# First layer norm moved into the per-tile loop with single-tile statistics, and the Scalar and Vector engines' work in the graph loop reordered

A Trainium2 kernel in raw Bass, reviewed for correctness before it was run.

## The reference

~~~python
import numpy as np
import jax
import jax.numpy as jnp
def _softmax(x, axis=-1):
    return jax.nn.softmax(x, axis=axis)
def _gelu(x):
    return jax.nn.gelu(x, approximate=True)
def _silu(x):
    return jax.nn.silu(x)
def _sigmoid(x):
    return jax.nn.sigmoid(x)
def _layernorm(x, axis=-1, eps=1e-05):
    m = jnp.mean(x, axis=axis, keepdims=True)
    v = jnp.var(x, axis=axis, keepdims=True)
    return (x - m) / jnp.sqrt(v + eps)
def _scatter_add(tgt, idx, src, axis=0):
    return tgt.at[idx].add(src)
def _segment_sum(src, seg, n):
    return jax.ops.segment_sum(src, seg, n)
kernel_name = 'mk_gnn_ffn_d1_gnn_r8_1ee2d4'
def setup_inputs(seed: int=0):
    np.random.seed(seed)
    _w = jnp.asarray
    def _rec_inputs():
        import jax
        import jax.numpy as jnp
        _gk = jax.random.key(seed)
        x = -0.0002117 + 1 * jax.random.normal(jax.random.fold_in(_gk, 1), (1250, 512), jnp.float32)
        _s = jax.random.randint(jax.random.fold_in(_gk, 2), (20000,), 0, 1250, jnp.int32)
        _d = jax.random.randint(jax.random.fold_in(_gk, 3), (20000,), 0, 1250, jnp.int32)
        _loop = jnp.arange(1250, dtype=jnp.int32)
        src = jnp.concatenate([_s, _d, _loop])
        dst = jnp.concatenate([_d, _s, _loop])
        _o = jnp.argsort(dst, stable=True)
        src = src[_o]
        dst = dst[_o]
        return (x, src, dst)
    x, src, dst = _rec_inputs()
    def _L0_gnn_setup():
        import jax, jax.numpy as jnp
        import numpy as np
        N = 6250
        IN_CH = 512
        OUT_CH = 512
        DEG = 32
        E = N * DEG
        key = jax.random.key(seed)
        kx, kwc, kwn, kb, ke = jax.random.split(key, 5)
        x = jax.random.normal(kx, (N, IN_CH), dtype=jnp.float32)
        bound = 1.0 / np.sqrt(IN_CH)
        wc = jax.random.uniform(kwc, (IN_CH, OUT_CH), minval=-bound, maxval=bound, dtype=jnp.float32)
        wn = jax.random.uniform(kwn, (IN_CH, OUT_CH), minval=-bound, maxval=bound, dtype=jnp.float32)
        bias = jax.random.uniform(kb, (OUT_CH,), minval=-bound, maxval=bound, dtype=jnp.float32)
        src = jnp.repeat(jnp.arange(N, dtype=jnp.int64), DEG)
        dst = jax.random.randint(ke, (E,), 0, N, dtype=jnp.int64)
        edge_index = jnp.stack([src, dst], axis=0)
        return {'x': x, 'wc': wc, 'wn': wn, 'bias': bias, 'edge_index': edge_index}
    _L0_gnn_all = _L0_gnn_setup()
    _L0_gnn_in = {k: v for k, v in _L0_gnn_all.items() if k in ('wc', 'wn', 'bias')}
    del _L0_gnn_all
    def _L0_ffn_setup():
        import jax, jax.numpy as jnp
        import numpy as np
        B, S, H, E, F = (4, 256, 512, 8, 512)
        key = jax.random.key(seed)
        k = jax.random.split(key, 7)
        x = jax.random.normal(k[0], (B, S, H), dtype=jnp.float32)
        Wr = jax.random.normal(k[1], (H, E), dtype=jnp.float32) / np.sqrt(H)
        br = jnp.zeros((E,), dtype=jnp.float32)
        W1 = jax.random.normal(k[2], (E, H, F), dtype=jnp.float32) / np.sqrt(H)
        b1 = jnp.zeros((E, F), dtype=jnp.float32)
        W2 = jax.random.normal(k[3], (E, F, H), dtype=jnp.float32) / np.sqrt(F)
        b2 = jnp.zeros((E, H), dtype=jnp.float32)
        return {'x': x, 'Wr': Wr, 'br': br, 'W1': W1, 'b1': b1, 'W2': W2, 'b2': b2}
    _L0_ffn_all = _L0_ffn_setup()
    _L0_ffn_in = {k: v for k, v in _L0_ffn_all.items() if k in ('Wr', 'br', 'W1', 'b1', 'W2', 'b2')}
    del _L0_ffn_all
    return {'x': x, 'src': src, 'dst': dst, 'L0_gnn_wc': _L0_gnn_in['wc'], 'L0_gnn_wn': _L0_gnn_in['wn'], 'L0_gnn_bias': _L0_gnn_in['bias'], 'L0_ffn_Wr': _L0_ffn_in['Wr'], 'L0_ffn_br': _L0_ffn_in['br'], 'L0_ffn_W1': _L0_ffn_in['W1'], 'L0_ffn_b1': _L0_ffn_in['b1'], 'L0_ffn_W2': _L0_ffn_in['W2'], 'L0_ffn_b2': _L0_ffn_in['b2']}
def reference(x, src, dst, L0_gnn_wc, L0_gnn_wn, L0_gnn_bias, L0_ffn_Wr, L0_ffn_br, L0_ffn_W1, L0_ffn_b1, L0_ffn_W2, L0_ffn_b2):
    import jax
    import jax.numpy as jnp
    def _L0_gnn_ref(x, wc, wn, bias, edge_index):
        import jax, jax.numpy as jnp
        import numpy as np
        N = 6250
        IN_CH = 512
        OUT_CH = 512
        DEG = 32
        E = N * DEG
        alpha = x @ wc
        beta = x @ wn
        src, dst = (edge_index[0], edge_index[1])
        sums = jax.ops.segment_sum(beta[dst], src, num_segments=x.shape[0])
        counts = jax.ops.segment_sum(jnp.ones_like(src, dtype=beta.dtype), src, num_segments=x.shape[0])
        gamma = sums / counts[:, None]
        return alpha + gamma + bias
    def _L0_ffn_ref(x, Wr, br, W1, b1, W2, b2):
        import jax, jax.numpy as jnp
        import numpy as np
        B, S, H, E, F = (4, 256, 512, 8, 512)
        b, s, h = x.shape
        xt = x.reshape(-1, h)
        logits = xt @ Wr + br
        probs = jax.nn.softmax(logits, axis=-1)
        G = jnp.max(probs, axis=-1)
        idx = jnp.argmax(probs, axis=-1)
        h1 = jax.nn.relu(jnp.einsum('nh,ehf->nef', xt, W1) + b1)
        eo = jnp.einsum('nef,efh->neh', h1, W2) + b2
        Eout = jnp.take_along_axis(eo, idx[:, None, None], axis=1)[:, 0, :]
        y = G[:, None] * Eout
        return y.reshape(b, s, h)
    edge_index = jnp.stack([src, dst])
    x = x + _L0_gnn_ref(_layernorm(x, axis=-1), L0_gnn_wc, L0_gnn_wn, L0_gnn_bias, edge_index)
    x = x + _L0_ffn_ref(_layernorm(x, axis=-1)[None], L0_ffn_Wr, L0_ffn_br, L0_ffn_W1, L0_ffn_b1, L0_ffn_W2, L0_ffn_b2)[0]
    return x
_drawn_inputs = setup_inputs
def setup_inputs(seed=0):
    import zlib
    import numpy as np
    out = dict(_drawn_inputs(seed))
    spreads = {'L0_ffn_br': (0.0, 0.1), 'L0_ffn_b1': (0.0, 0.348), 'L0_ffn_b2': (0.0, 0.1)}
    factors = {}
    for name, (base, spread) in spreads.items():
        noise = np.random.default_rng([zlib.crc32(name.encode()), seed]).standard_normal(out[name].shape)
        drawn = base * np.exp(spread * noise) if base else spread * noise
        out[name] = jnp.asarray(drawn.astype(out[name].dtype))
    for name, factor in factors.items():
        out[name] = (out[name] * factor).astype(out[name].dtype)
    return out
~~~

## The kernel before

This version passed the check below.

Parts that the change does not touch are left out, as marked.

~~~python
import numpy as np
import concourse.bass as bass
from concourse import mybir
from contextlib import ExitStack
P = 128
H = 512
KC = H // P
N = 1250
E_EDGES = 41250
NEXP = 8
NT = -(-N // P)
LAST = N - (NT - 1) * P
NS = NT * P
ET = -(-E_EDGES // P)
TPC = 33
ETP = NT * TPC
GRP = 3
NG = TPC // GRP
SB = NT
MARGIN = 12
WIN = 28
WC = WIN * SB
QN = 32
QB = P // QN
QC = QN * SB
ROW = H + 2
TOKT = (N - NEXP) // P + NEXP
SLOTS = TOKT * P
PAD_SRC, PAD_DST = 16384, 8192
N_PAD_EDGES = ETP * P - E_EDGES
EPS = 1e-5
HB = NT // 2
TURN = 4
ROUNDS = -(-SB // TURN)
NPAY = 6
AHEAD = 4
ADJ_EXACT = 2048
ACT_TILES = [r for r in range(TPC) if (r + 1) * 16 // TPC > r * 16 // TPC]
BASE = [P * r // TPC - MARGIN for r in range(TPC)]
# ... lines 40 to 47 left out
OPEN = {}
CLOSE = {}
# ... lines 50 to 53 left out
T_ID = 0
T_TRI = T_ID + P
T_IOTA = T_TRI + P
T_BASE = T_IOTA + WC
T_VALID = T_BASE + ETP
T_PAD = T_VALID + NT
T_PAY = T_PAD + NT
T_KMOD = T_PAY + NT * NPAY
T_DIFF = T_KMOD + 1
T_COLS = T_DIFF + P
T_WIDE = HB * P
# ... lines 65 to 93 left out
def build(nc, x, src, dst, wc, wn, bias, Wr, br, W1, b1, W2, b2, tab, out):
    f32, bf16, f16, i32 = mybir.dt.float32, mybir.dt.bfloat16, mybir.dt.float16, mybir.dt.int32
    ALU, ACT, AX = mybir.AluOpType, mybir.ActivationFunctionType, mybir.AxisListType.X
    beta_rows = nc.dram_tensor("beta_rows", (NS, H), f32, kind="Internal").ap()
    node_rows = nc.dram_tensor("node_rows", (NS, ROW), f32, kind="Internal").ap()
    ctx = ExitStack()
    with ctx:
        def sb(name, shape, dt):
            return ctx.enter_context(nc.sbuf_tensor(name, shape, dt))
        def pb(name, shape, dt=f32):
            return ctx.enter_context(nc.psum_tensor(name, shape, dt))
        def sem(name):
            return ctx.enter_context(nc.semaphore(name))
        w1_sb = sb("w1_sb", [P, NEXP * KC * H], f32)
        w2_sb = sb("w2_sb", [P, NEXP * KC * H], f32)
        BP = 3 * NT * H
        beta = w2_sb[:, 0:BP // 2].bitcast(bf16).rearrange("p (a i n) -> p a i n", a=3, i=NT)
        OH = P + WC
# ... lines 112 to 125 left out
        X = xrow[:, :].rearrange("p (i c) -> p i c", i=NT)
# ... lines 127 to 142 left out
        trib = sb("trib", [P, P], bf16)
        onesb = sb("onesb", [P, P], bf16)
        onesf = sb("onesf", [P, P], f32)
        iota16 = sb("iota16", [P, WC], f16)
        raw = w1_sb[:, 0:2 * 3 * P].bitcast(i32).rearrange("p (a c) -> p a c", a=2)
        rawf = w1_sb[:, 6 * P:12 * P].rearrange("p (a c) -> p a c", a=2)
        lane = w1_sb[:, 12 * P:12 * P + ETP].bitcast(i32)
        block_i = w1_sb[:, 16 * P:16 * P + ETP].bitcast(i32)
        missed = w1_sb[:, 20 * P:20 * P + ETP]
        e0 = BP // 2 + TPC * OH // 2
        src_i = w2_sb[:, e0:e0 + ETP].bitcast(i32)
        dst_f, lane_f, key = (w2_sb[:, e0 + k * ETP:e0 + (k + 1) * ETP] for k in (1, 2, 3))
        b2_sb = w2_sb[0:NEXP, e0 + 4 * ETP:e0 + 4 * ETP + H]
        assert e0 + 4 * ETP + H <= NEXP * KC * H
        lane_half = sb("lane_half", [P, ETP], f32)
        stats = sb("stats", [P, NT, 6], f32)
        mv = sb("mv", [P, NT, 2], f32)
        std = sb("std", [P, NT], f32)
        rstd = sb("rstd", [P, NT], f32)
        taker = sb("taker", [P, 3], f32)
        eps = sb("eps", [P, 1], f32)
        zero_col = sb("zero_col", [P, 1], f32)
        bank_sums = sb("bank_sums", [P, NT * QB], f32)
        checks = sb("checks", [P, 2], f32)
        flag_f = sb("flag_f", [P, 1], f32)
        flag_i = sb("flag_i", [P, 1], i32)
        count = sb("count", [P, 1], f32)
        rcount = sb("rcount", [P, 1], f32)
        stat2 = sb("stat2", [P, 6], f32)
        mv2 = sb("mv2", [P, 2], f32)
        std2 = sb("std2", [P, 1], f32)
        gather_col = sb("gather_col", [P, 1], i32)
        wr_sb = sb("wr_sb", [P, KC, NEXP], f32)
        br_b = sb("br_b", [P, NEXP], f32)
        b1_rows = sb("b1_rows", [NEXP * KC, P], f32)
        b1T = sb("b1T", [P, NEXP * KC], f32)
        b2_rest = part[0:NEXP, :]
        b2_part = sb("b2_part", [NEXP, 3, H], bf16)
        b2_stack = sb("b2_stack", [P, H], bf16)
# ... lines 182 to 206 left out
        slot_tile, slot_lane = sb("slot_tile", [P, NT], i32), sb("slot_lane", [P, NT], i32)
        slot_tile_f, slot_lane_f = sb("slot_tile_f", [P, NT], f32), sb("slot_lane_f", [P, NT], f32)
        tile_hot = carve(NT * TOKT).rearrange("p (i j) -> p i j", i=NT)
        sent = carve(NT * NPAY * TOKT // 2).bitcast(bf16).rearrange("p (i v j) -> p i v j", i=NT, v=NPAY)
        got = carve(NPAY * TOKT).rearrange("p (v j) -> p v j", v=NPAY)
        node_f, out_f = sb("node_f", [P, TOKT], f32), sb("out_f", [P, TOKT], f32)
        node_i, out_i = sb("node_i", [P, TOKT], i32), sb("out_i", [P, TOKT], i32)
        gate_s = sb("gate_s", [P, TOKT], f32)
        bankA = [pb(f"bankA{q}", [P, H]) for q in range(QB)]
        bankT = pb("bankT", [P, H])
        bankB = pb("bankB", [P, H])
        bankC = pb("bankC", [P, H])
        bankR = pb("bankR", [P, H])
        names = """edges_loaded tables_loaded small_loaded wn_loaded wc_loaded w1_loaded w2_loaded
            pad_rows_zero edge_pads_set iota_ready consts_ready edges_float edges_turned edges_turned_out
            var_ready std_ready rstd_ready xn_ready bias_added xT_turned xT_ready beta_done beta_hi beta_rest
            beta_mid beta_kept alpha_done alpha_added hot_ready tiles_done bank_out turned turned_out
            sums_checked checks_summed flag_ready dve_pre dve_in act_pre
            took took_slow sums_done x1_ready x1_kept dve_fast dve_slow var2_ready std2_ready xn2_ready xn2_turned xT2_ready logits_done
            shift_ready exp_ready chosen ranked dve_route slots_ready experts_ready b1_ready pick_ready
            b1_turned b2_parts b2_stacked stairs_ready rows_kept rows_stored later_rows sent_ready at_slots nodes_ready diff_ready
            xs_ready xs_turned xs_out h_done h_out h_turned hT_ready y_done y_ready row_ready y_stored
            beta_whole beta_stored wide_loaded slow_lists col_ready got_rows wide_ready edge_summed slow_x1
            act_relu pool_pre b1col_ready dve_ffn""".split()
        S = {n: sem(n) for n in names}
        x_loaded = [sem(f"x_loaded{i}") for i in range(NT)]
        rows_got = [sem(f"rows_got{j}") for j in range(AHEAD)]
        def s(name):
            return S[name]
        w1v = w1_sb[:, :].rearrange("p (e k n) -> p e k n", e=NEXP, k=KC)
        w2v = w2_sb[:, :].rearrange("p (e k n) -> p e k n", e=NEXP, k=KC)
        block = ctx.enter_context(nc.Block())
        @block.sync
        def _(sp):
            sp.dma_start(X[:, 0, 0:H], x[0:P, :]).then_inc(x_loaded[0], 16)
            sp.wait_ge(s("edge_pads_set"), 1)
            for a, ids in enumerate((src, dst)):
# ... lines 244 to 254 left out
            for i in range(1, NT):
                n = P if i < NT - 1 else LAST
                if i == NT - 1:
                    sp.wait_ge(s("pad_rows_zero"), 1)
                sp.dma_start(X[0:n, i, 0:H], x[i * P:i * P + n, :]).then_inc(x_loaded[i], 16)
            sp.wait_ge(s("iota_ready"), 3)
            for e in range(NEXP):
                sp.dma_start(w1v[:, e], W1[e].rearrange("(k p) n -> p k n", p=P)).then_inc(s("w1_loaded"), 16)
            sp.wait_ge(s("flag_ready"), 1)
            slow = sp.value_load(flag_i[0:1, 0:1], min_val=0, max_val=1 << 30)
            def store_rows():
                with sp.Fori(0, NT) as i:
                    sp.wait_ge(s("x1_kept"), i + 1)
                    sp.wait_ge(s("rows_kept"), i + 1)
                    sp.dma_start(node_rows[bass.ds(i * P, P), :],
                                 X[:, bass.ds(i, 1), :].squeeze(1)).then_inc(s("rows_stored"), 16)
            with sp.If(slow == 0):
                store_rows()
# ... lines 273 to 286 left out
        def _(pool):
# ... lines 288 to 294 left out
            pool.memset(b2_stack[:, :], 0.0).then_inc(s("consts_ready"), 1)
            pool.dma_start(bias_b[:, :], bias.partition_broadcast(P)).then_inc(s("small_loaded"), 16)
            pool.dma_start(br_b[:, :], br.partition_broadcast(P)).then_inc(s("small_loaded"), 16)
            pool.dma_start(wr_sb[:, :, :], Wr.rearrange("(k p) n -> p k n", p=P)).then_inc(s("small_loaded"), 16)
            pool.dma_start(b1_rows[:, :], b1.rearrange("e (c p) -> (e c) p", p=P)).then_inc(s("small_loaded"), 16)
            pool.dma_start(b2_sb, b2).then_inc(s("small_loaded"), 16)
            def take_wait(took, col):
                pool.tensor_tensor(taker[:, col:col + 1], eps[:, :], eps[:, :], ALU.add).then_inc(took, 1)
            last_node, last_beta = pool.to_reg(N - 1), pool.to_reg(NS - 1)
            pool.wait_ge(s("small_loaded"), 80)
            with pool.Fori(0, NT) as i:
                pool.wait_ge(s("xn_ready"), i + 1)
                pool.tensor_tensor(X[:, bass.ds(i, 1), 0:H].squeeze(1), X[:, bass.ds(i, 1), 0:H].squeeze(1),
                                   bias_b[:, :], ALU.add).then_inc(s("bias_added"), 1)
            pool.wait_ge(s("b2_parts"), 3)
            pool.wait_ge(s("consts_ready"), 1)
# ... lines 311 to 316 left out
            with pool.Else():
                pool.wait_ge(s("beta_stored"), 16 * NT)
                pool.wait_ge(s("slow_lists"), 2)
                def gather(t, h):
# ... lines 321 to 325 left out
                    pool.indirect_dma_start(got_row, None, beta_rows,
                                            bass.IndirectOffsetOnAxis(ap=gather_col[:, :], axis=0),
                                            bounds_check=last_beta, oob_is_err=False).then_inc(s("got_rows"), 16)
                for h in range(2):
                    gather(0, h)
# ... lines 331 to 335 left out
            for j in range(TOKT):
                pool.indirect_dma_start(rows[:, j, :], None, node_rows,
                                        bass.IndirectOffsetOnAxis(ap=node_i[:, j:j + 1], axis=0),
                                        bounds_check=last_beta, oob_is_err=False
                                        ).then_inc(rows_got[j] if j < AHEAD else s("later_rows"), 16)
            def store_result(j):
                wait_for(pool, s("took"), j)
                pool.wait_ge(s("y_ready"), j + 1)
                take_wait(s("took"), 1)
                pool.indirect_dma_start(out, bass.IndirectOffsetOnAxis(ap=row_at[:, :], axis=0), y_out, None,
                                        bounds_check=last_node, oob_is_err=False).then_inc(s("y_stored"), 16)
            store_result(0)
            with pool.Fori(1, TOKT) as j:
                store_result(j)
        @block.scalar
        def _(act):
            def bank_evac(c, q):
                nc.scalar.activation(chunk[:, :, q * QN:(q + 1) * QN],
                                     bankA[q][:, 0:QC].rearrange("p (d s) -> p s d", s=SB), ACT.Copy,
                                     accum_out=bank_sums[:, bass.ds(c * QB + q, 1)]).then_inc(s("bank_out"), 1)
            def turned_evac(c, k):
                n = min(TURN, SB - k * TURN) * P
                act.wait_ge(s("turned"), c * ROUNDS + (k + 1))
                nc.scalar.copy(adj[:, bass.ds(c, 1), k * TURN * P:k * TURN * P + n].squeeze(1),
                               bankR[:, 0:n]).then_inc(s("turned_out"), 1)
            def stairs(i, g, first):
                if not first:
                    act.wait_ge(s("tiles_done"), i * NG + (g + 1 - NG))
                for r in range(g * GRP, (g + 1) * GRP):
                    if r in ACT_TILES:
                        last = nc.scalar.activation(ring[:, r, 0:P], iota16[:, 0:P], ACT.Sign, scale=-1.0,
                                                    bias=lane_half[:, bass.ds(i * TPC + r, 1)])
                last.then_inc(s("stairs_ready"), 1)
            act.wait_ge(s("consts_ready"), 1)
            act.wait_ge(s("var_ready"), 1)
            nc.scalar.activation(std[:, 0:1], mv[:, 0:1, 1], ACT.Sqrt, bias=eps[:, 0:1]).then_inc(s("std_ready"), 1)
            def body(i, first):
                if first:
                    act.wait_ge(s("xT_turned"), 1)
                    nc.scalar.copy(xT[:, :], bankT[:, :]).then_inc(s("xT_ready"), 1)
                    act.wait_ge(s("iota_ready"), 2)
                    for g in range(4):
                        stairs(i, g, first)
                else:
                    stairs(i, 0, first)
                    stairs(i, 1, first)
                    act.wait_ge(s("xT_turned"), i + 1)
                    act.wait_ge(s("alpha_done"), i)
                    nc.scalar.copy(xT[:, :], bankT[:, :]).then_inc(s("xT_ready"), 1)
                    act.wait_ge(s("tiles_done"), i * NG + (CLOSE[(-1, QB - 1)] // GRP + 1))
                    bank_evac(i - 1, QB - 1)
                    stairs(i, 2, first)
                    stairs(i, 3, first)
                act.wait_ge(s("beta_done"), i + 1)
                nc.scalar.copy(beta[:, 0, bass.ds(i, 1), :].squeeze(1), bankB[:, :]).then_inc(s("beta_hi"), 1)
                if not first:
                    turned_evac(i - 1, 0)
                stairs(i, 4, first)
                act.wait_ge(s("beta_rest"), i + 1)
                nc.scalar.copy(beta[:, 1, bass.ds(i, 1), :].squeeze(1), part[:, :]).then_inc(s("beta_mid"), 1)
                if not first:
                    turned_evac(i - 1, 1)
                stairs(i, 5, first)
                stairs(i, 6, first)
                if not first:
                    turned_evac(i - 1, 2)
                g = 7
                for q in range(QB - 1):
                    act.wait_ge(s("tiles_done"), i * NG + (CLOSE[(0, q)] // GRP + 1))
                    bank_evac(i, q)
                    for g in ((7, 8), (9,), (10,))[q]:
                        stairs(i, g, first)
                if first:
                    act.wait_ge(s("var_ready"), 2)
                    nc.scalar.activation(std[:, 1:], mv[:, 1:, 1], ACT.Sqrt, bias=eps[:, 0:1]).then_inc(s("std_ready"), 1)
            body(0, True)
            with act.Fori(1, NT) as i:
                body(i, False)
            act.wait_ge(s("tiles_done"), NT * NG)
            bank_evac(NT - 1, QB - 1)
            for k in range(ROUNDS):
                turned_evac(NT - 1, k)
            def second_norm(i):
                act.wait_ge(s("var2_ready"), i + 1)
                nc.scalar.activation(std2[:, :], mv2[:, 1:2], ACT.Sqrt, bias=eps[:, 0:1]).then_inc(s("std2_ready"), 1)
                nc.scalar.copy(X[:, bass.ds(i, 1), 0:H].squeeze(1), part[:, :]).then_inc(s("x1_kept"), 1)
                act.wait_ge(s("xn2_turned"), i + 1)
                wait_for(act, s("logits_done"), i)
                nc.scalar.copy(xT[:, :], bankT[:, :]).then_inc(s("xT2_ready"), 1)
            act.wait_ge(s("flag_ready"), 1)
            slow = act.value_load(flag_i[0:1, 0:1], min_val=0, max_val=1 << 30)
            with act.If(slow == 0):
                second_norm(0)
                with act.Fori(1, NT) as i:
                    second_norm(i)
            with act.Else():
                second_norm(0)
                with act.Fori(1, NT) as i:
                    second_norm(i)
            act.nop()
            act.wait_ge(s("shift_ready"), 1)
            nc.scalar.activation(expo[:, :, :], shifted[:, :, :], ACT.Exp).then_inc(s("exp_ready"), 1)
            def xs_evac(j):
                act.wait_ge(s("xs_turned"), j + 1)
                nc.scalar.copy(xT[:, :], bankT[:, :]).then_inc(s("xs_out"), 1)
            def relu(j):
                act.wait_ge(s("h_turned"), j + 1)
                act.wait_ge(s("b1col_ready"), j + 1)
                for c in range(KC):
                    last = nc.scalar.activation(hidT[:, c * P:(c + 1) * P], bankC[:, c * P:(c + 1) * P], ACT.Relu,
                                                bias=b1_col[:, c:c + 1])
                last.then_inc(s("hT_ready"), 1)
            xs_evac(0)
            with act.Fori(0, TOKT - 1) as j:
                xs_evac(j + 1)
                relu(j)
            relu(TOKT - 1)
        @block.vector
        def _(dve):
            V = nc.vector
            ch = Chain(dve, s("dve_pre"))
            V.memset(X[96:P, NT - 1, 0:H], 0.0).then_inc(s("pad_rows_zero"), 1)
            dve.wait_ge(x_loaded[0], 16)
            ch.link(V.bn_stats(stats[:, 0, :], X[:, 0, 0:H]))
            V.bn_aggr(mv[:, 0, :], stats[:, 0, :]).then_inc(s("var_ready"), 1)
            dve.wait_ge(s("tables_loaded"), 16)
            V.tensor_copy(iota16[:, :], tabs[:, T_IOTA:T_IOTA + WC])
            V.tensor_copy(trib[:, :], tabs[:, T_TRI:T_TRI + P])
            V.tensor_copy(pay[:, :, :], tabs[:, T_PAY:T_PAY + NT * NPAY].rearrange("p (i v) -> p i v", i=NT))
            V.tensor_copy(diff[:, :], tabs[:, T_DIFF:T_DIFF + P]).then_inc(s("iota_ready"), 1)
            dve.wait_ge(s("std_ready"), 1)
            V.reciprocal(rstd[:, 0:1], std[:, 0:1]).then_inc(s("rstd_ready"), 1)
            dve.wait_ge(s("rstd_ready"), 1)
            V.tensor_scalar(xn[:, :], X[:, 0, 0:H], mv[:, 0, 0:1], rstd[:, 0:1], ALU.subtract,
                            ALU.mult).then_inc(s("xn_ready"), 1)
            dve.wait_ge(s("edges_loaded"), 16 * 8)
            V.tensor_copy(rawf, raw).then_inc(s("edges_float"), 1)
            dve.wait_ge(s("edges_turned"), 1)
            ch.link(V.tensor_copy(src_i, bankA[0][:, 0:ETP]))
            V.tensor_copy(dst_f, bankA[1][:, 0:ETP]).then_inc(s("edges_turned_out"), 1)
            V.tensor_scalar(lane, src_i, P - 1, None, ALU.bitwise_and)
            ch.link(V.tensor_scalar(block_i, src_i, 7, None, ALU.arith_shift_right))
            V.tensor_copy(lane_f, lane)
            V.tensor_scalar(lane_half[:, :], lane, 0.5, None, ALU.add)
            dve.wait_ge(s("edges_turned_out"), 1)
            ch.link(V.scalar_tensor_tensor(key, dst_f, float(SB), block_i, ALU.mult, ALU.add))
            V.tensor_tensor(key, key, tabs[:, T_BASE:T_BASE + ETP], ALU.subtract).then_inc(s("iota_ready"), 1)
            dve.wait_ge(s("iota_ready"), 2)
            def checks_and_norms():
                ch.link(V.tensor_scalar(missed, key, float(WC), None, ALU.is_ge))
                ch.link(V.scalar_tensor_tensor(missed, key, 0.0, missed, ALU.is_lt, ALU.add))
                V.tensor_reduce(checks[:, 0:1], missed, AX, ALU.add).then_inc(s("iota_ready"), 1)
                for i in range(1, NT):
                    dve.wait_ge(x_loaded[i], 16)
                    last = V.bn_stats(stats[:, i, :], X[:, i, 0:H])
                ch.link(last)
                for i in range(1, NT):
                    last = V.bn_aggr(mv[:, i, :], stats[:, i, :])
                last.then_inc(s("var_ready"), 1)
            def norm(i):
                dve.wait_ge(s("xT_turned"), i)
                V.tensor_scalar(xn[:, :], X[:, bass.ds(i, 1), 0:H].squeeze(1), mv[:, bass.ds(i, 1), 0],
                                rstd[:, bass.ds(i, 1)], ALU.subtract, ALU.mult).then_inc(s("xn_ready"), 1)
            def body(i, first=False, final=False):
                for g in range(NG):
                    if first and g == 6:
                        checks_and_norms()
                    if g == 4 and not first and not final:
                        norm(i + 1)
                    if not first:
                        dve.wait_ge(s("tiles_done"), i * NG + (g + 1 - NG))
                    for r in range(g * GRP, (g + 1) * GRP):
                        if r not in ACT_TILES:
                            V.tensor_scalar(ring[:, r, 0:P], iota16[:, 0:P], lane_f[:, bass.ds(i * TPC + r, 1)], 0.5,
                                            ALU.is_le, ALU.subtract)
                        last = V.tensor_scalar(ring[:, r, P:OH], iota16[:, :], key[:, bass.ds(i * TPC + r, 1)],
                                               1.0 if r in ACT_TILES else 2.0, ALU.is_equal, ALU.mult)
                    last.then_inc(s("hot_ready"), 1)
                    if g == 8:
                        dve.wait_ge(s("beta_hi"), i + 1)
                        V.tensor_tensor(part[:, :], bankB[:, :], beta[:, 0, bass.ds(i, 1), :].squeeze(1),
                                        ALU.subtract).then_inc(s("beta_rest"), 1)
                    if g == 10:
                        dve.wait_ge(s("beta_mid"), i + 1)
                        V.tensor_tensor(beta[:, 2, bass.ds(i, 1), :].squeeze(1), part[:, :],
                                        beta[:, 1, bass.ds(i, 1), :].squeeze(1), ALU.subtract).then_inc(s("beta_kept"), 1)
                        dve.wait_ge(s("alpha_done"), i + 1)
                        dve.wait_ge(s("bias_added"), i + 1)
                        V.tensor_tensor(X[:, bass.ds(i, 1), 0:H].squeeze(1), X[:, bass.ds(i, 1), 0:H].squeeze(1),
                                        bankC[:, :], ALU.add).then_inc(s("alpha_added"), 1)
            body(0, first=True)
            dve.wait_ge(s("std_ready"), 2)
            V.reciprocal(rstd[:, 1:], std[:, 1:]).then_inc(s("rstd_ready"), 1)
            dve.wait_ge(s("rstd_ready"), 2)
            norm(1)
            with dve.Fori(1, NT - 1) as i:
                body(i)
            body(NT - 1, final=True)
            dve.wait_ge(s("small_loaded"), 80)
            V.tensor_copy(b2_part[:, 0, :], b2_sb).then_inc(s("b2_parts"), 1)
            dve.wait_ge(s("b2_parts"), 1)
            ch.link(V.tensor_tensor(b2_rest, b2_sb, b2_part[:, 0, :], ALU.subtract))
            V.tensor_copy(b2_part[:, 1, :], b2_rest).then_inc(s("b2_parts"), 1)
            dve.wait_ge(s("b2_parts"), 2)
            V.tensor_tensor(b2_part[:, 2, :], b2_rest, b2_part[:, 1, :], ALU.subtract).then_inc(s("b2_parts"), 1)
            dve.wait_ge(s("bank_out"), NT * QB)
            ch.link(V.tensor_reduce(count[:, :], bank_sums[:, :], AX, ALU.max))
            V.tensor_scalar(checks[:, 1:2], count[:, :], float(ADJ_EXACT), None, ALU.is_ge).then_inc(s("sums_checked"), 1)
            dve.wait_ge(s("checks_summed"), 1)
            ch.link(V.tensor_reduce(flag_f[:, :], bankB[:, 0:2], AX, ALU.add))
            V.tensor_scalar(flag_i[:, :], flag_f[:, :], float(N_PAD_EDGES), None, ALU.subtract).then_inc(s("flag_ready"), 1)
            dve.wait_ge(s("b1_turned"), 1)
            V.tensor_copy(b1T[:, :], bankC[:, 0:NEXP * KC]).then_inc(s("b1_ready"), 1)
            def second_norm(i, ch):
                ch.link(V.bn_stats(stat2[:, :], part[:, :]))
                V.tensor_copy(taker[:, 0:1], stat2[:, 0:1])
                V.bn_aggr(mv2[:, 0:2], stat2[:, :]).then_inc(s("var2_ready"), 1)
                dve.wait_ge(s("std2_ready"), i + 1)
                ch.link(V.reciprocal(mv2[:, 1:2], std2[:, :]))
                wait_for(dve, s("xn2_turned"), i)
                V.tensor_scalar(xn[:, :], part[:, :], mv2[:, 0:1], mv2[:, 1:2], ALU.subtract, ALU.mult).then_inc(s("xn2_ready"), 1)
                V.tensor_copy(X[:, bass.ds(i, 1), H:H + 2].squeeze(1), mv2[:, :]).then_inc(s("rows_kept"), 1)
            dve.wait_ge(s("flag_ready"), 1)
            slow = dve.value_load(flag_i[0:1, 0:1], min_val=0, max_val=1 << 30)
            with dve.If(slow == 0):
                def graph_out(i, par):
# ... lines 562 to 566 left out
                    wait_for(dve, s("x1_kept"), i)
                    V.scalar_tensor_tensor(part[:, :], bankA[par][:, :], rcount[:, 0:1], Xi, ALU.mult, ALU.add).then_inc(s("x1_ready"), 1)
                    dve.wait_ge(s("x1_ready"), i + 1)
                    second_norm(i, c)
# ... lines 571 to 576 left out
            with dve.Else():
                def rejoin(i):
# ... lines 579 to 583 left out
                    V.tensor_tensor(whole_beta, part[:, :], beta[:, 2, bass.ds(i, 1), :].squeeze(1),
                                    ALU.add).then_inc(s("beta_whole"), 1)
                rejoin(0)
                with dve.Fori(1, NT) as i:
                    rejoin(i)
                V.tensor_scalar(gather_at, dst_f, float(NS - 1), None, ALU.min).then_inc(s("slow_lists"), 1)
                dve.wait_ge(s("wide_loaded"), 16)
                for h in range(2):
                    V.tensor_scalar(src_rel, src_i, float(h * T_WIDE), None, ALU.subtract).then_inc(s("slow_lists"), 1)
                    dve.wait_ge(s("slow_lists"), 2 + h)
                    def wide(t):
# ... lines 595 to 603 left out
                    for b in range(HB):
# ... lines 605 to 607 left out
                        V.scalar_tensor_tensor(X[:, i, 0:H], sums[b][:, :], rcount[:, 0:1], X[:, i, 0:H],
                                               ALU.mult, ALU.add).then_inc(s("slow_x1"), 1)
                dve.wait_ge(s("slow_x1"), NT)
                def block_norm(i):
                    wait_for(dve, s("x1_kept"), i)
                    wait_for(dve, s("xn2_ready"), i)
                    V.tensor_copy(part[:, :], X[:, bass.ds(i, 1), 0:H].squeeze(1)).then_inc(s("x1_ready"), 1)
                    dve.wait_ge(s("x1_ready"), i + 1)
                    second_norm(i, Chain(dve, s("dve_slow"), NT + 4 * HB + i * 2))
# ... lines 617 to 629 left out
            ch.link(V.tensor_reduce(top[:, :], logit[:, :, :], AX, ALU.max))
            V.tensor_tensor(shifted[:, :, :], logit[:, :, :], over_exp(top[:, :]), ALU.subtract).then_inc(s("shift_ready"), 1)
            ch.link(V.tensor_tensor(eqmax[:, :, :], logit[:, :, :], over_exp(top[:, :]), ALU.is_equal))
            ch.link(V.scalar_tensor_tensor(place[:, :, :], eqmax[:, :, :], -float(NEXP), over_tiles(iota8_up), ALU.mult, ALU.add))
            ch.link(V.tensor_reduce(best[:, :], place[:, :, :], AX, ALU.min))
            ch.link(V.tensor_scalar(best[:, :], best[:, :], float(NEXP - 1), None, ALU.min))
            ch.link(V.tensor_tensor(eqmax[:, :, :], over_tiles(iota8), over_exp(best[:, :]), ALU.is_equal))
            V.tensor_tensor(hot[:, :, :], eqmax[:, :, :], over_exp(valid), ALU.mult).then_inc(s("chosen"), 1)
            dve.wait_ge(s("exp_ready"), 1)
            ch.link(V.tensor_reduce(esum[:, :], expo[:, :, :], AX, ALU.add))
# ... lines 640 to 671 left out
            V.tensor_tensor(sent[:, :, :, :], tile_hot[:, :, :].unsqueeze(2).broadcast_to(sh),
                            pay[:, :, :].unsqueeze(3).broadcast_to(sh), ALU.mult).then_inc(s("sent_ready"), 1)
            dve.wait_ge(s("at_slots"), 1)
            ch.link(V.tensor_copy(got[:, :, :], bankC[:, 2 * P:2 * P + NPAY * TOKT].rearrange("p (v j) -> p v j", v=NPAY)))
# ... lines 676 to 697 left out
            def xs_norm(j):
                wait_for(dve, s("xs_turned"), j)
                r = rows[:, bass.ds(j, 1), :].squeeze(1)
                V.tensor_scalar(xn[:, :], r[:, 0:H], r[:, H:H + 1], r[:, H + 1:H + 2], ALU.subtract,
                                ALU.mult).then_inc(s("xs_ready"), 1)
            def h_evac(j):
                dve.wait_ge(s("h_done"), j + 1)
                V.tensor_copy(hid, bankB[:, :]).then_inc(s("h_out"), 1)
                wait_for(dve, s("hT_ready"), j)
                V.tensor_copy(b1_col[:, :], b1_sel[:, bass.ds(j, 1), :].squeeze(1)).then_inc(s("b1col_ready"), 1)
            def result(j):
                dve.wait_ge(s("y_done"), j + 1)
# ... lines 710 to 712 left out
                V.scalar_tensor_tensor(y_out, bankA[0][:, :], gate_s[:, bass.ds(j, 1)], r[:, 0:H], ALU.mult,
                                       ALU.add).then_inc(s("y_ready"), 1)
            dve.wait_ge(rows_got[0], 16)
            xs_norm(0)
            V.tensor_scalar(pick[:, :, :], exp_f[:, :].unsqueeze(2).broadcast_to([P, TOKT, P]),
                            tabs[:, T_KMOD:T_KMOD + 1], None, ALU.is_equal).then_inc(s("pick_ready"), 1)
            dve.wait_ge(rows_got[1], 16)
            xs_norm(1)
# ... lines 721 to 735 left out
        def _(pe):
# ... lines 737 to 743 left out
            def turn(c, k):
                pe.wait_ge(s("bank_out"), (c + 1) * QB)
                wait_for(pe, s("turned_out"), c * ROUNDS + k)
                for b in range(k * TURN, min((k + 1) * TURN, SB)):
                    at = (b - k * TURN) * P
                    last = mm(bankR[:, at:at + P], chunk[:, b, :], diff[:, :], start=True, stop=True)
                last.then_inc(s("turned"), 1)
            def tiles(i, g, first, final):
                pe.wait_ge(s("hot_ready"), i * NG + (g + 1))
                pe.wait_ge(s("stairs_ready"), i * NG + (g + 1))
                for r in range(g * GRP, (g + 1) * GRP):
                    for c, q, k0, n, col in segments(r):
# ... lines 756 to 758 left out
                        if start:
                            if c == 1:
                                pe.wait_ge(s("bank_out"), i * QB + (q + 1))
                            elif not first:
                                pe.wait_ge(s("bank_out"), i * QB + (q + 1 - QB))
                        last = mm(bankA[q][:, col:col + n], ring[:, r, 0:P], ring[:, r, P + k0:P + k0 + n],
                                  start=start, stop=True, skip_group_check=True)
                last.then_inc(s("tiles_done"), 1)
            def body(i, first=False, final=False):
                pe.wait_ge(s("xn_ready"), i + 1)
                for c in range(KC):
                    last = nc.tensor.transpose(bankT[:, c * P:(c + 1) * P], xn[:, c * P:(c + 1) * P], ident)
                last.then_inc(s("xT_turned"), 1)
                if not first:
                    tiles(i, 0, first, final)
                    tiles(i, 1, first, final)
                if first:
                    turn_edges()
                pe.wait_ge(s("xT_ready"), i + 1)
                if first:
                    pe.wait_ge(s("wn_loaded"), 16)
                else:
                    pe.wait_ge(s("beta_rest"), i)
                for c in range(KC):
                    last = mm(bankB[:, :], xT[:, c * P:(c + 1) * P], wn_sb[:, c, :], start=c == 0, stop=c == KC - 1)
                last.then_inc(s("beta_done"), 1)
                if not first:
                    turn(i - 1, 0)
                    tiles(i, 2, first, final)
                    tiles(i, 3, first, final)
                    turn(i - 1, 1)
                    pe.wait_ge(s("alpha_added"), i)
                else:
                    pe.wait_ge(s("wc_loaded"), 16)
                for c in range(KC):
                    last = mm(bankC[:, :], xT[:, c * P:(c + 1) * P], wc_sb[:, c, :], start=c == 0, stop=c == KC - 1)
                last.then_inc(s("alpha_done"), 1)
                if not first:
                    turn(i - 1, 2)
# ... lines 798 to 807 left out
            body(NT - 1, final=True)
            pe.wait_ge(s("alpha_added"), NT)
            pe.wait_ge(s("small_loaded"), 80)
            nc.tensor.transpose(bankC[:, 0:NEXP * KC], b1_rows[:, :], ident[0:NEXP * KC, 0:NEXP * KC]).then_inc(s("b1_turned"), 1)
            turn(NT - 1, 0)
            turn(NT - 1, 1)
            pe.wait_ge(s("sums_checked"), 1)
            pe.wait_ge(s("beta_rest"), NT)
            mm(bankB[:, 0:2], onesf[:, :], checks[:, :], start=True, stop=True).then_inc(s("checks_summed"), 1)
            turn(NT - 1, 2)
            pe.wait_ge(s("turned_out"), ROUNDS * NT)
# ... lines 819 to 823 left out
            def router(i):
# ... lines 825 to 828 left out
                last.then_inc(s("logits_done"), 1)
            pe.wait_ge(s("beta_kept"), NT)
            pe.wait_ge(s("flag_ready"), 1)
            slow = pe.value_load(flag_i[0:1, 0:1], min_val=0, max_val=1 << 30)
            with pe.If(slow == 0):
                def sums(i, par, first=False):
                    lhs = [adj[:, d, bass.ds(i * P, P)] for d in range(NT)]
                    for d in range(NT):
# ... lines 837 to 855 left out
            with pe.Else():
                acc = [bankA[0], bankA[1], bankA[2], bankA[3], bankT]
                def edge(t, first=False):
                    pe.wait_ge(s("got_rows"), (t + 1) * 16)
                    pe.wait_ge(s("wide_ready"), t + 1)
# ... lines 861 to 879 left out
            W = NT * NEXP
# ... lines 881 to 943 left out
_INS = ['x', 'src', 'dst', 'L0_gnn_wc', 'L0_gnn_wn', 'L0_gnn_bias', 'L0_ffn_Wr', 'L0_ffn_br', 'L0_ffn_W1', 'L0_ffn_b1',
        'L0_ffn_W2', 'L0_ffn_b2']
def kernel(**inputs):
# ... lines 947 to 950 left out
    for name in _INS:
        a = np.ascontiguousarray(inputs[name])
        arrays[f"in_{name}"] = a
        args.append(nc.dram_tensor(f"in_{name}", a.shape, mybir.dt.from_np(a.dtype), kind="ExternalInput").ap())
    t = tables()
    arrays["tables"] = t
    args.append(nc.dram_tensor("tables", t.shape, mybir.dt.float32, kind="ExternalInput").ap())
    args.append(nc.dram_tensor("result", (N, H), mybir.dt.float32, kind="ExternalOutput").ap())
# ... lines 959 to 962 left out
~~~

## The change

The first layer norm no longer computes statistics for all later node tiles in one burst during the first trip. Each trip now prepares the next tile's statistics, standard deviation, reciprocal and normalised rows between its groups of one-hot tiles, using one set of `stats`, `mv`, `std` and `rstd`. The third beta part and the alpha addition of a tile move into the following trip. On ScalarE, the first two stair groups of the next tile are issued at the end of a trip, so that TensorE can start the next tile at once.

~~~diff
--- before.py
+++ after.py
@@ -154,12 +154,12 @@
         dst_f, lane_f, key = (w2_sb[:, e0 + k * ETP:e0 + (k + 1) * ETP] for k in (1, 2, 3))
         b2_sb = w2_sb[0:NEXP, e0 + 4 * ETP:e0 + 4 * ETP + H]
         assert e0 + 4 * ETP + H <= NEXP * KC * H
         lane_half = sb("lane_half", [P, ETP], f32)
-        stats = sb("stats", [P, NT, 6], f32)
-        mv = sb("mv", [P, NT, 2], f32)
-        std = sb("std", [P, NT], f32)
-        rstd = sb("rstd", [P, NT], f32)
+        stats = sb("stats", [P, 6], f32)
+        mv = sb("mv", [P, 2], f32)
+        std = sb("std", [P, 1], f32)
+        rstd = sb("rstd", [P, 1], f32)
         taker = sb("taker", [P, 3], f32)
         eps = sb("eps", [P, 1], f32)
         zero_col = sb("zero_col", [P, 1], f32)
         bank_sums = sb("bank_sums", [P, NT * QB], f32)
@@ -218,9 +218,9 @@
         bankC = pb("bankC", [P, H])
         bankR = pb("bankR", [P, H])
         names = """edges_loaded tables_loaded small_loaded wn_loaded wc_loaded w1_loaded w2_loaded
             pad_rows_zero edge_pads_set iota_ready consts_ready edges_float edges_turned edges_turned_out
-            var_ready std_ready rstd_ready xn_ready bias_added xT_turned xT_ready beta_done beta_hi beta_rest
+            stats_ready var_ready std_ready rstd_ready xn_ready bias_added xT_turned xT_ready beta_done beta_hi beta_rest
             beta_mid beta_kept alpha_done alpha_added hot_ready tiles_done bank_out turned turned_out
             sums_checked checks_summed flag_ready dve_pre dve_in act_pre
             took took_slow sums_done x1_ready x1_kept dve_fast dve_slow var2_ready std2_ready xn2_ready xn2_turned xT2_ready logits_done
             shift_ready exp_ready chosen ranked dve_route slots_ready experts_ready b1_ready pick_ready
@@ -365,53 +365,62 @@
                     if r in ACT_TILES:
                         last = nc.scalar.activation(ring[:, r, 0:P], iota16[:, 0:P], ACT.Sign, scale=-1.0,
                                                     bias=lane_half[:, bass.ds(i * TPC + r, 1)])
                 last.then_inc(s("stairs_ready"), 1)
+            def root(i):
+                act.wait_ge(s("var_ready"), i + 1)
+                nc.scalar.activation(std[:, :], mv[:, 1:2], ACT.Sqrt, bias=eps[:, 0:1]).then_inc(s("std_ready"), 1)
+            def xT_copy(i):
+                act.wait_ge(s("xT_turned"), i + 1)
+                nc.scalar.copy(xT[:, :], bankT[:, :]).then_inc(s("xT_ready"), 1)
             act.wait_ge(s("consts_ready"), 1)
-            act.wait_ge(s("var_ready"), 1)
-            nc.scalar.activation(std[:, 0:1], mv[:, 0:1, 1], ACT.Sqrt, bias=eps[:, 0:1]).then_inc(s("std_ready"), 1)
-            def body(i, first):
+            root(0)
+            def body(i, first=False, final=False):
+                def bank(q):
+                    act.wait_ge(s("tiles_done"), i * NG + (CLOSE[(0, q)] // GRP + 1))
+                    bank_evac(i, q)
                 if first:
-                    act.wait_ge(s("xT_turned"), 1)
-                    nc.scalar.copy(xT[:, :], bankT[:, :]).then_inc(s("xT_ready"), 1)
+                    xT_copy(0)
                     act.wait_ge(s("iota_ready"), 2)
                     for g in range(4):
                         stairs(i, g, first)
+                    root(1)
                 else:
-                    stairs(i, 0, first)
-                    stairs(i, 1, first)
-                    act.wait_ge(s("xT_turned"), i + 1)
+                    if not final:
+                        root(i + 1)
                     act.wait_ge(s("alpha_done"), i)
-                    nc.scalar.copy(xT[:, :], bankT[:, :]).then_inc(s("xT_ready"), 1)
+                    xT_copy(i)
                     act.wait_ge(s("tiles_done"), i * NG + (CLOSE[(-1, QB - 1)] // GRP + 1))
                     bank_evac(i - 1, QB - 1)
-                    stairs(i, 2, first)
-                    stairs(i, 3, first)
+                    for g in range(2, 6):
+                        stairs(i, g, first)
+                    turned_evac(i - 1, 0)
                 act.wait_ge(s("beta_done"), i + 1)
                 nc.scalar.copy(beta[:, 0, bass.ds(i, 1), :].squeeze(1), bankB[:, :]).then_inc(s("beta_hi"), 1)
+                if first:
+                    stairs(i, 4, first)
+                    stairs(i, 5, first)
+                stairs(i, 6, first)
                 if not first:
-                    turned_evac(i - 1, 0)
-                stairs(i, 4, first)
+                    turned_evac(i - 1, 1)
+                stairs(i, 7, first)
+                stairs(i, 8, first)
                 act.wait_ge(s("beta_rest"), i + 1)
                 nc.scalar.copy(beta[:, 1, bass.ds(i, 1), :].squeeze(1), part[:, :]).then_inc(s("beta_mid"), 1)
-                if not first:
-                    turned_evac(i - 1, 1)
-                stairs(i, 5, first)
-                stairs(i, 6, first)
+                stairs(i, 9, first)
+                stairs(i, 10, first)
                 if not first:
                     turned_evac(i - 1, 2)
-                g = 7
-                for q in range(QB - 1):
-                    act.wait_ge(s("tiles_done"), i * NG + (CLOSE[(0, q)] // GRP + 1))
-                    bank_evac(i, q)
-                    for g in ((7, 8), (9,), (10,))[q]:
-                        stairs(i, g, first)
-                if first:
-                    act.wait_ge(s("var_ready"), 2)
-                    nc.scalar.activation(std[:, 1:], mv[:, 1:, 1], ACT.Sqrt, bias=eps[:, 0:1]).then_inc(s("std_ready"), 1)
+                bank(0)
+                bank(1)
+                if not final:
+                    stairs(i + 1, 0, False)
+                    stairs(i + 1, 1, False)
+                bank(2)
             body(0, True)
-            with act.Fori(1, NT) as i:
-                body(i, False)
+            with act.Fori(1, NT - 1) as i:
+                body(i)
+            body(NT - 1, final=True)
             act.wait_ge(s("tiles_done"), NT * NG)
             bank_evac(NT - 1, QB - 1)
             for k in range(ROUNDS):
                 turned_evac(NT - 1, k)
@@ -455,19 +464,20 @@
             V = nc.vector
             ch = Chain(dve, s("dve_pre"))
             V.memset(X[96:P, NT - 1, 0:H], 0.0).then_inc(s("pad_rows_zero"), 1)
             dve.wait_ge(x_loaded[0], 16)
-            ch.link(V.bn_stats(stats[:, 0, :], X[:, 0, 0:H]))
-            V.bn_aggr(mv[:, 0, :], stats[:, 0, :]).then_inc(s("var_ready"), 1)
+            V.bn_stats(stats[:, :], X[:, 0, 0:H]).then_inc(s("stats_ready"), 1)
+            dve.wait_ge(s("stats_ready"), 1)
+            V.bn_aggr(mv[:, :], stats[:, :]).then_inc(s("var_ready"), 1)
             dve.wait_ge(s("tables_loaded"), 16)
             V.tensor_copy(iota16[:, :], tabs[:, T_IOTA:T_IOTA + WC])
             V.tensor_copy(trib[:, :], tabs[:, T_TRI:T_TRI + P])
             V.tensor_copy(pay[:, :, :], tabs[:, T_PAY:T_PAY + NT * NPAY].rearrange("p (i v) -> p i v", i=NT))
             V.tensor_copy(diff[:, :], tabs[:, T_DIFF:T_DIFF + P]).then_inc(s("iota_ready"), 1)
             dve.wait_ge(s("std_ready"), 1)
-            V.reciprocal(rstd[:, 0:1], std[:, 0:1]).then_inc(s("rstd_ready"), 1)
+            V.reciprocal(rstd[:, :], std[:, :]).then_inc(s("rstd_ready"), 1)
             dve.wait_ge(s("rstd_ready"), 1)
-            V.tensor_scalar(xn[:, :], X[:, 0, 0:H], mv[:, 0, 0:1], rstd[:, 0:1], ALU.subtract,
+            V.tensor_scalar(xn[:, :], X[:, 0, 0:H], mv[:, 0:1], rstd[:, :], ALU.subtract,
                             ALU.mult).then_inc(s("xn_ready"), 1)
             dve.wait_ge(s("edges_loaded"), 16 * 8)
             V.tensor_copy(rawf, raw).then_inc(s("edges_float"), 1)
             dve.wait_ge(s("edges_turned"), 1)
@@ -480,58 +490,65 @@
             dve.wait_ge(s("edges_turned_out"), 1)
             ch.link(V.scalar_tensor_tensor(key, dst_f, float(SB), block_i, ALU.mult, ALU.add))
             V.tensor_tensor(key, key, tabs[:, T_BASE:T_BASE + ETP], ALU.subtract).then_inc(s("iota_ready"), 1)
             dve.wait_ge(s("iota_ready"), 2)
-            def checks_and_norms():
-                ch.link(V.tensor_scalar(missed, key, float(WC), None, ALU.is_ge))
-                ch.link(V.scalar_tensor_tensor(missed, key, 0.0, missed, ALU.is_lt, ALU.add))
-                V.tensor_reduce(checks[:, 0:1], missed, AX, ALU.add).then_inc(s("iota_ready"), 1)
-                for i in range(1, NT):
-                    dve.wait_ge(x_loaded[i], 16)
-                    last = V.bn_stats(stats[:, i, :], X[:, i, 0:H])
-                ch.link(last)
-                for i in range(1, NT):
-                    last = V.bn_aggr(mv[:, i, :], stats[:, i, :])
-                last.then_inc(s("var_ready"), 1)
-            def norm(i):
-                dve.wait_ge(s("xT_turned"), i)
-                V.tensor_scalar(xn[:, :], X[:, bass.ds(i, 1), 0:H].squeeze(1), mv[:, bass.ds(i, 1), 0],
-                                rstd[:, bass.ds(i, 1)], ALU.subtract, ALU.mult).then_inc(s("xn_ready"), 1)
+            def beta_kept(i):
+                dve.wait_ge(s("beta_mid"), i + 1)
+                V.tensor_tensor(beta[:, 2, bass.ds(i, 1), :].squeeze(1), part[:, :],
+                                beta[:, 1, bass.ds(i, 1), :].squeeze(1), ALU.subtract).then_inc(s("beta_kept"), 1)
+            def add_alpha(i):
+                dve.wait_ge(s("alpha_done"), i + 1)
+                dve.wait_ge(s("bias_added"), i + 1)
+                V.tensor_tensor(X[:, bass.ds(i, 1), 0:H].squeeze(1), X[:, bass.ds(i, 1), 0:H].squeeze(1),
+                                bankC[:, :], ALU.add).then_inc(s("alpha_added"), 1)
             def body(i, first=False, final=False):
                 for g in range(NG):
-                    if first and g == 6:
-                        checks_and_norms()
-                    if g == 4 and not first and not final:
-                        norm(i + 1)
                     if not first:
                         dve.wait_ge(s("tiles_done"), i * NG + (g + 1 - NG))
+                    if g == 2 and not final:
+                        dve.wait_ge(s("stats_ready"), i + 2)
+                        dve.wait_ge(s("xn_ready"), i + 1)
                     for r in range(g * GRP, (g + 1) * GRP):
                         if r not in ACT_TILES:
                             V.tensor_scalar(ring[:, r, 0:P], iota16[:, 0:P], lane_f[:, bass.ds(i * TPC + r, 1)], 0.5,
                                             ALU.is_le, ALU.subtract)
                         last = V.tensor_scalar(ring[:, r, P:OH], iota16[:, :], key[:, bass.ds(i * TPC + r, 1)],
                                                1.0 if r in ACT_TILES else 2.0, ALU.is_equal, ALU.mult)
                     last.then_inc(s("hot_ready"), 1)
-                    if g == 8:
+                    if g == 0 and not first:
+                        beta_kept(i - 1)
+                    if g == 1:
+                        if not first:
+                            add_alpha(i - 1)
+                        else:
+                            dve.wait_ge(x_loaded[1], 16)
+                        if not final:
+                            V.bn_stats(stats[:, :], X[:, bass.ds(i + 1, 1), 0:H].squeeze(1)).then_inc(s("stats_ready"), 1)
+                    if g == 2 and not final:
+                        V.bn_aggr(mv[:, :], stats[:, :]).then_inc(s("var_ready"), 1)
+                    if g == 3 and not final:
+                        dve.wait_ge(s("std_ready"), i + 2)
+                        V.reciprocal(rstd[:, :], std[:, :]).then_inc(s("rstd_ready"), 1)
+                    if g == 4 and not final:
+                        dve.wait_ge(s("rstd_ready"), i + 2)
+                        dve.wait_ge(s("xT_turned"), i + 1)
+                        V.tensor_scalar(xn[:, :], X[:, bass.ds(i + 1, 1), 0:H].squeeze(1), mv[:, 0:1], rstd[:, :],
+                                        ALU.subtract, ALU.mult).then_inc(s("xn_ready"), 1)
+                    if g == 9:
                         dve.wait_ge(s("beta_hi"), i + 1)
                         V.tensor_tensor(part[:, :], bankB[:, :], beta[:, 0, bass.ds(i, 1), :].squeeze(1),
                                         ALU.subtract).then_inc(s("beta_rest"), 1)
-                    if g == 10:
-                        dve.wait_ge(s("beta_mid"), i + 1)
-                        V.tensor_tensor(beta[:, 2, bass.ds(i, 1), :].squeeze(1), part[:, :],
-                                        beta[:, 1, bass.ds(i, 1), :].squeeze(1), ALU.subtract).then_inc(s("beta_kept"), 1)
-                        dve.wait_ge(s("alpha_done"), i + 1)
-                        dve.wait_ge(s("bias_added"), i + 1)
-                        V.tensor_tensor(X[:, bass.ds(i, 1), 0:H].squeeze(1), X[:, bass.ds(i, 1), 0:H].squeeze(1),
-                                        bankC[:, :], ALU.add).then_inc(s("alpha_added"), 1)
             body(0, first=True)
-            dve.wait_ge(s("std_ready"), 2)
-            V.reciprocal(rstd[:, 1:], std[:, 1:]).then_inc(s("rstd_ready"), 1)
-            dve.wait_ge(s("rstd_ready"), 2)
-            norm(1)
+            ch.link(V.tensor_scalar(missed, key, float(WC), None, ALU.is_ge))
+            ch.link(V.scalar_tensor_tensor(missed, key, 0.0, missed, ALU.is_lt, ALU.add))
+            for i in range(2, NT):
+                dve.wait_ge(x_loaded[i], 16)
+            V.tensor_reduce(checks[:, 0:1], missed, AX, ALU.add).then_inc(s("iota_ready"), 1)
             with dve.Fori(1, NT - 1) as i:
                 body(i)
             body(NT - 1, final=True)
+            beta_kept(NT - 1)
+            add_alpha(NT - 1)
             dve.wait_ge(s("small_loaded"), 80)
             V.tensor_copy(b2_part[:, 0, :], b2_sb).then_inc(s("b2_parts"), 1)
             dve.wait_ge(s("b2_parts"), 1)
             ch.link(V.tensor_tensor(b2_rest, b2_sb, b2_part[:, 0, :], ALU.subtract))
~~~

## The check

The check is the build for the chip, then a run in the instruction-level simulator with its race detector on. The run must end, and the outputs must be finite and agree with the reference within bounds. The ways it can end:

A. it passes
B. a data race: two accesses to the same memory (SBUF, PSUM or DRAM) that nothing orders, a PSUM bank conflict among them
C. a semaphore race: a wait that different increments can meet, or an increment or clear that is not ordered with a wait and can change what the wait sees
D. deadlock or hang: instructions wait on each other for ever, whether the build finds the cycle, the simulator stops, or the run times out
E. NaN or inf turns up in an output or on the way
F. wrong values: finite, but they differ from the reference by more than the check allows
G. a read of memory that was never written or still holds another tile's data, or an access out of bounds
H. the build refuses the kernel: no space, an operand or instruction that the hardware rules do not allow, or a check of the builder such as low-precision accumulation
I. the chip stops the program with an error

## The review, before the run

**Single-buffered statistics (most new risk).** VectorE's trip i handles tile i+1 in this order: `bn_stats` at g=1, `bn_aggr` at g=2, reciprocal at g=3, `xn` at g=4.
- `stats`: `bn_aggr` runs after `stats_ready >= i + 2`. The next `bn_stats` comes a trip later, after `std_ready >= i + 2`, which ScalarE raises only after `var_ready`. Both directions are ordered.
- `mv`: it is overwritten only after `xn_ready >= i + 1`, so the previous `tensor_scalar` has read it. VectorE already waited for the previous root through `std_ready`. The new mean reaches `xn` by way of `var_ready` and `std_ready`.
- `std`: `root(i + 1)` waits for `var_ready >= i + 2`, which follows VectorE's own wait on the previous `rstd_ready`. The old reciprocal has therefore finished.
- `rstd`: the rewrite at g=3 follows the `xn_ready` wait at g=2, and the read at g=4 follows `rstd_ready >= i + 2`.
- `xn`: it is written after `xT_turned >= i + 1`.

**Counts.** Roots run for 0, for 1 in trip 0, and for 2..9 in trips 1..8, which makes 10 increments. VectorE's last wait is `std_ready >= 10`, in trip 8. `stats_ready`, `var_ready`, `rstd_ready` and `xn_ready` also reach 10. Stairs run 0..10 plus (1,0),(1,1) in trip 0. Each later trip does 2..10 plus two ahead, and the final trip does 2..10. That is 110 in order, matching `i * NG + (g + 1)`.

**Ring.** `stairs(i + 1, 0, False)` waits for `tiles_done >= 11i + 1` and group 1 for 11i + 2. These are exactly the previous users of those slots.

**Banks and chunk.** `BASE` and `WIN` give closes for banks 0, 1 and 2 at r = 11, 19 and 27, so the waits are 11i + 4, + 7 and + 10. The evacuation order stays 0, 1, 2, then 3 in the next trip, so every `bank_out` threshold keeps its meaning. `bank(0)` overwrites `chunk` only after `turned_evac(i - 1, 2)`, when all three turns have read it. Tile group 10 opens bank 0 and needs `bank_out >= 4i + 1`; `bank(0)` needs only group 3, so there is no cycle.

**Deadlock.**
- `root(i + 1)` now precedes `xT_copy(i)`. It needs VectorE's g=2, which needs `beta_mid >= i`, `alpha_done >= i`, `bias_added >= i` and `tiles_done >= 11(i-1) + 3`. All of these come from trip i-1.
- TensorE runs tile groups 0 and 1 before waiting for `xT_ready`, and their stairs were issued in the previous trip.
- `turn(i - 1, 1)` needs the first turned evacuation, which follows stairs 2..5; those wait only on the previous tile.
- ScalarE waits for `beta_rest >= i + 1`, raised at g=9. VectorE reaches it with `beta_hi` and `std_ready` already supplied.
- In trip 0, `root(1)` follows four stair groups and needs only `x_loaded[1]` beyond earlier work.

**`part`, `bankB`, `bankC`, `xT`.** `beta_kept(i - 1)` at g=0 waits for `beta_mid` before `part` is rewritten at g=9. TensorE still waits for `beta_rest` before reusing `bankB` and for `alpha_added` before reusing `bankC`. `beta_kept(NT - 1)` and `add_alpha(NT - 1)` run before `b2_rest` reuses `part`. `xT_copy` is guarded by `alpha_done >= i`.

**Loads.** `x_loaded[2..9]` are awaited before the loop reads those tiles. SyncE queues all X loads before its `iota_ready >= 3` wait, so the later `missed` reduction only delays W1, and W1 still cannot overwrite `missed` early. GpSimd adds bias to X[i] only after `xn_ready`, hence after both statistics and normalisation.

**Shapes and numerics.** `[P,6]`, `[P,2]` and `[P,1]` match the earlier slices, and the arithmetic is unchanged. The sum of X, bias and alpha keeps its order.

**Least trusted place.** `V.bn_stats(stats[:, :], X[:, bass.ds(i + 1, 1), 0:H].squeeze(1))` reads through a register offset, while every other shown `bn_stats` has a static address. `second_norm` also puts a copy between a register wait and `bn_aggr`. The new code keeps that distance, because the g=2 waits come before the `tensor_scalar` group. `bn_stats` itself already follows a register wait in the slow path's `block_norm`.

Chances: A 0.81, B 0.06, C 0.01, D 0.04, E 0.01, F 0.02, G 0.01, H 0.03, I 0.01.

Forecast: A

## The result

The version passed the check.

## An earlier try

An earlier version of this change failed with a data race:

~~~text
RaceCondition: Single-core race (core 0)
READ(chunk) without proper synchronization with prior op WRITE(chunk) which is Activation instruction #42, but this READ is only synchronized with Activation instructions through #40.
Prior Instruction I-515 : ACT Activation out=[dt.float16@chunk_set:[[1280, 128], [128, 10], [1, 32]], dt.float32@bank_sums_set:R[Activation_tmp_513][[40, 128], [1, 1]]] in=[dt.float32@bankA0_set:[[512, 128], [1, 10], [10, 32]], 0, 1, 0] func=ActivationFunctionType.Copy  update:S[bank_out]++1
Current Instruction I-2131 :  PE Matmult wait:S[turned_out]>=2 out=[dt.float32@bankR_set:[[512, 128], [1, 128]]] in=[dt.float16@diff_set:[[128, 128], [1, 128]], dt.float16@chunk_set+1024:[[1280, 128], [1, 128]]] start_tensor_calc=True stop_tensor_calc=True tile_size=(128, 128) tile_position=(0, 0) 
~~~

From that version to this one:

~~~diff
--- before.py
+++ after.py
@@ -397,26 +397,26 @@
                 act.wait_ge(s("beta_done"), i + 1)
                 nc.scalar.copy(beta[:, 0, bass.ds(i, 1), :].squeeze(1), bankB[:, :]).then_inc(s("beta_hi"), 1)
                 if first:
                     stairs(i, 4, first)
                     stairs(i, 5, first)
                 stairs(i, 6, first)
                 if not first:
                     turned_evac(i - 1, 1)
                 stairs(i, 7, first)
-                bank(0)
                 stairs(i, 8, first)
                 act.wait_ge(s("beta_rest"), i + 1)
                 nc.scalar.copy(beta[:, 1, bass.ds(i, 1), :].squeeze(1), part[:, :]).then_inc(s("beta_mid"), 1)
                 stairs(i, 9, first)
                 stairs(i, 10, first)
                 if not first:
                     turned_evac(i - 1, 2)
+                bank(0)
                 bank(1)
                 if not final:
                     stairs(i + 1, 0, False)
                     stairs(i + 1, 1, False)
                 bank(2)
             body(0, True)
             with act.Fori(1, NT - 1) as i:
                 body(i)
             body(NT - 1, final=True)
~~~

## Why

**The chunk buffer, which decided the earlier try.** ScalarE's `bank_evac(c, q)` writes 32 columns of each of the ten blocks of `chunk` for tile c. TensorE's `turn(c, k)` reads `chunk[:, b, :]` in three rounds: b = 0..3, 4..7 and 8..9. There is only one `chunk`, so tile i may not write it until all three rounds of tile i-1 have read it.

The earlier try had `bank(0)` right after `stairs(i, 7, first)`, before `turned_evac(i - 1, 2)`. The refused read has `wait:S[turned_out]>=2` and `chunk_set+1024`. With `ROUNDS` = 3, a wait of c * 3 + k = 2 means c = 0, k = 2. Also 1024 / 128 = 8, so the read is the first matmul of `turn(0, 2)`.

Counting ScalarE's activations from one, `root(0)` to `bank(2)` of trip 0 make 26. Trip 1 then runs as follows:
- `root(2)`, `xT_copy(1)` and `bank_evac(0, 3)` are 27 to 29.
- Six stairs of groups 2 to 5 end at 35.
- `turned_evac(0, 0)` is 36, the `beta_hi` copy is 37, and group 6's two stairs end at 39.
- `turned_evac(0, 1)` is 40, group 7's one stair is 41, and the moved `bank(0)` is 42.

This matches the report: the read is ordered after #40, and #42 wrote tile 1 into the buffer.

The wait inside `bank` could not help. It needs tile group 3 (`tiles_done >= 11i + 4`), and TensorE issues `tiles(i, 3, first, final)` before `turn(i - 1, 2)`.

In the passing version `bank(0)` follows `turned_evac(i - 1, 2)`. That copy waits for `turned >= (i - 1) * 3 + 3`, raised by the last matmul of the third round. The printed difference moves only this line, so the two runs decide this point.

**Single statistics buffers.** Each of `stats`, `mv`, `std` and `rstd` now serves every tile.
- `bn_aggr` follows `dve.wait_ge(s("stats_ready"), i + 2)`.
- It overwrites `mv` only after `dve.wait_ge(s("xn_ready"), i + 1)`, so the last normalisation has read the old mean. The old square root had already passed through `std_ready`.
- `root(i + 1)` waits for `var_ready >= i + 2`, which VectorE raises after its wait on the previous reciprocal.

The `xn_ready` wait may be more than is needed: `stats_ready >= i + 2` is raised by a VectorE instruction issued after that normalisation, and VectorE's queue is in order (not run without it).

**Root before the transpose copy.** ScalarE issues `root(i + 1)` near the head of trip i, before the copy that raises `beta_hi`. VectorE supplies `var_ready` at g=2 and waits for `beta_hi >= i + 1` only at g=9. The `beta_mid`, `alpha_done` and `bias_added` values needed at g=0 and g=1 belong to tile i-1. Had `bn_aggr` come after the g=9 wait, ScalarE at `root(i + 1)` would wait for VectorE, and VectorE for the later `beta_hi` copy: a deadlock (not run).

**Deferred beta and alpha.** `beta_kept(i - 1)` reads `part` at g=0, and `part` is rewritten at g=9 of the same trip. `add_alpha(i - 1)` at g=1 releases `bankC`, and TensorE still waits for `alpha_added >= i`. The two calls after the last body finish tile 9 before `b2_rest` reuses `part`.

**Stairs ahead.** `stairs(i + 1, 0, False)` waits for `tiles_done >= 11i + 1`, the previous use of that ring group. The increments of `stairs_ready` stay in tile and group order, 110 in all.

**Not settled.** No run removed any of these waits; only the place of `bank(0)` was tried both ways, so the need for each wait is read from the code. Nothing shown says which branch of `slow` the check took.

## On a chip

The pass leaves speed open. The Trainium skill's page "ScalarE: Activation LUTs" gives about 2.7 µs for a switch of table set and a loose error budget for sqrt, and the code now runs `ACT.Sqrt` among `ACT.Sign` stairs in nearly every trip. Nothing shown says whether Sign and Sqrt share a set, and no timing is shown.

## The review in hindsight

The forecast was right. The deciding step was "`bank(0)` overwrites `chunk` only after `turned_evac(i - 1, 2)`, when all three turns have read it", which is the order the earlier try lacked.

Two real flaws remain. "`bank(0)` needs only group 3, so there is no cycle" counts only the wait inside `bank`. ScalarE is in order, so `bank(0)` also stands behind the `beta_rest` wait, stairs 10 and `turned_evac(i - 1, 2)`. The conclusion holds because group 10's stairs need only the previous tile's `tiles_done`, `beta_rest` needs no tile group of this trip past group 1, and TensorE issues `turn(i - 1, 2)` ahead of group 10.

The least trusted place was given as the register-addressed `bn_stats`, though the one run that failed shows the position of `bank(0)` was the tender spot. The place was checked, but in one line and without saying that `tiles_done` gives no protection there.

## What to carry to other kernels

When an evacuation is moved within an engine's stream, list the readers of its destination as well as the producer of its source. A wait that the source is complete need not mean that the destination's last reader has finished. Here the protection was the position behind `turned_evac(i - 1, 2)`, and no wait at the write itself, so the place of one line decided between a race and a pass. In a race report, the semaphore value and the access offset can name the trip and the round, and the instruction numbers can be counted out against the code.
